# A change to a kernel

A Trainium2 kernel in raw Bass. Each change is traced through the code before it is run; then its result is given, and at the end why.

## The inputs

From the reference program:

~~~python
kernel_name = 'mk_adj_resnorm_d1_adj_64_b69400'
_drawn_inputs = setup_inputs
def setup_inputs(seed: int = 0):
    np.random.seed(seed)
    _w = jnp.asarray
    def _rec_inputs():
        import jax
        import jax.numpy as jnp
        _gk = jax.random.key(seed)
        x = -9.806e-05 + 1 * jax.random.normal(jax.random.fold_in(_gk, 1), (8192, 64), jnp.float32)
        _a = jax.random.bernoulli(jax.random.fold_in(_gk, 2), 0.000488281, (8192, 8192))
        _a = jnp.logical_or(_a, jnp.swapaxes(_a, -1, -2))
        _a = jnp.logical_or(_a, jnp.eye(8192, dtype=bool))
        adj = _a.astype(jnp.int32)
        return x, adj
    x, adj = _rec_inputs()
    def _L0_gnn_setup():
        import jax, jax.numpy as jnp
        import numpy as np
        ALPHA = 0.2
        NEG_BIG = -9000000000000000.0
        key = jax.random.key(seed)
        k1, k2, k3, k4, k5 = jax.random.split(key, 5)
        N, M, F_in, F_out = (8192, 8192, 64, 64)
        item_embs = jax.random.normal(k1, (N, F_in), dtype=jnp.float32)
        entity_embs = jax.random.normal(k2, (M, F_in), dtype=jnp.float32)
        adj = jax.random.randint(k3, (N, M), 0, 2, dtype=jnp.int32)
        W = jax.random.normal(k4, (F_in, F_out), dtype=jnp.float32)
        a = jax.random.normal(k5, (2 * F_out, 1), dtype=jnp.float32)
        return {'item_embs': item_embs, 'entity_embs': entity_embs, 'adj': adj, 'W': W, 'a': a}
    _L0_gnn_all = _L0_gnn_setup()
    _L0_gnn_in = {k: v for k, v in _L0_gnn_all.items() if k in ('entity_embs', 'W', 'a', )}
    del _L0_gnn_all
    return {
        "x": x,
        "adj": adj,
        "L0_gnn_entity_embs": _L0_gnn_in["entity_embs"],
        "L0_gnn_W": _L0_gnn_in["W"],
        "L0_gnn_a": _L0_gnn_in["a"],
    }
def setup_inputs(seed=0):
    import zlib
    import numpy as np
    out = dict(_drawn_inputs(seed))
    spreads = {}
    factors = {}
    for name, (base, spread) in spreads.items():
        noise = np.random.default_rng([zlib.crc32(name.encode()), seed]).standard_normal(out[name].shape)
        drawn = base * np.exp(spread * noise) if base else spread * noise
        out[name] = jnp.asarray(drawn.astype(out[name].dtype))
    for name, factor in factors.items():
        out[name] = (out[name] * factor).astype(out[name].dtype)
    return out
~~~

## The kernel

This version passes the check below.

~~~python
from contextlib import ExitStack
import concourse.bass as bass
from concourse import mybir
ALU = mybir.AluOpType
ACT = mybir.ActivationFunctionType
AX_X = mybir.AxisListType.X
F32 = mybir.dt.float32
BF16 = mybir.dt.bfloat16
I32 = mybir.dt.int32
P = 128
ROWS_PER_SB = 512
RB = ROWS_PER_SB // P
GROUP_COLS = 2048
GT = GROUP_COLS // P
SLOTS = 6
EDGE = 2.0 ** -64
FROM_EDGE = 2.0 ** 64
NO_MAX = -3.0e38
ALPHA = 0.2
EPS = 1e-5
LEAD = 5
X_BUFS = 3
CYCLE = 3
ORDER = "ADADAADADA"
ITEMS = []
for _kind in ORDER:
    _first = sum(2 if k == "A" else 1 for k, _, _ in ITEMS)
    ITEMS.append((_kind, _first, sum(1 for k, _, _ in ITEMS if k == _kind)))
NI = len(ITEMS)
NA = ORDER.count("A")
ND = ORDER.count("D")
assert 2 * NA + ND == GT and NA % 2 == 0 and ND == RB
D_AT = [i for i, (k, _, _) in enumerate(ITEMS) if k == "D"]
SPREAD_S_AT, CLEAR_AT = 1, 8
def item_before(kind, nth, back):
    count = NA if kind == "A" else ND
    wrapped = (nth - back) % count
    where = [i for i, (k, _, q) in enumerate(ITEMS) if k == kind and q == wrapped][0]
    return where + NI * ((nth - back) // count)
def build_gat_layer(nc, x, adj, ent, W, a, out):
    N, M = adj.shape
    F = W.shape[0]
    FA = F + 1
    JT = M // P
    G = M // GROUP_COLS
    SB = N // ROWS_PER_SB
    assert W.shape[1] == F and N == SB * ROWS_PER_SB and M == G * GROUP_COLS
    with ExitStack() as ctx:
        def sb_t(name, shape, dt=F32):
            return ctx.enter_context(nc.sbuf_tensor(name, shape, dt))
        def sem(name):
            return ctx.enter_context(nc.semaphore(name))
        adj_in = sb_t("adj_in", [P, RB, GROUP_COLS], I32)
        mask = sb_t("mask", [P, SLOTS, RB, GROUP_COLS], BF16)
        t_row = sb_t("t_row", [P, M], BF16)
        ent_aug = sb_t("ent_aug", [P, JT, FA])
        probs_a = sb_t("probs_a", [P, 2, 2 * ROWS_PER_SB])
        probs_d = sb_t("probs_d", [P, 2, ROWS_PER_SB])
        s_row = sb_t("s_row", [P, 2, ROWS_PER_SB])
        x_sb = sb_t("x_sb", [P, X_BUFS, RB, F])
        t_col = sb_t("t_col", [P, JT])
        t_hi = sb_t("t_hi", [P, JT])
        t_lo = sb_t("t_lo", [P, JT])
        t_below = sb_t("t_below", [P, JT])
        t_ends_part = sb_t("t_ends_part", [P, 2])
        t_ends_col = sb_t("t_ends_col", [2, 1])
        t_ends_diag = sb_t("t_ends_diag", [2, 2])
        t_ends = sb_t("t_ends", [P, 2])
        t_ref = sb_t("t_ref", [P, 1])
        t_least = sb_t("t_least", [P, 1])
        t_shift = sb_t("t_shift", [P, 1])
        ident = sb_t("ident", [P, P])
        ident_bf = sb_t("ident_bf", [P, P], BF16)
        ones = sb_t("ones", [P, P])
        zeros_bf = sb_t("zeros_bf", [P, ROWS_PER_SB], BF16)
        w_in = sb_t("w_in", [F, F])
        w_t = sb_t("w_t", [F, F])
        a_in = sb_t("a_in", [F, 2])
        a_rep = sb_t("a_rep", [F, 2, P])
        wa = sb_t("wa", [P, 2, F])
        ent_sum = sb_t("ent_sum", [P, FA])
        diag = sb_t("diag", [P, 2, ROWS_PER_SB])
        v_diag = sb_t("v_diag", [P, 2, ROWS_PER_SB], BF16)
        s_col = sb_t("s_col", [P, RB])
        t_max_part = sb_t("t_max_part", [P, RB, G])
        t_max = sb_t("t_max", [P, RB])
        top = sb_t("top", [P, RB])
        guard = sb_t("guard", [P, RB])
        v_col = sb_t("v_col", [P, RB])
        no_edge = sb_t("no_edge", [P, 3, RB])
        dot_junk = sb_t("dot_junk", [P, RB, F])
        sums = sb_t("sums", [P, RB, FA])
        inv_den = sb_t("inv_den", [P, RB])
        h = sb_t("h", [P, RB, F])
        h_neg = sb_t("h_neg", [P, RB, F])
        y = sb_t("y", [P, RB, F])
        stat = sb_t("stat", [P, 6, RB])
        rstd_guess = sb_t("rstd_guess", [P, RB])
        minus_half = sb_t("minus_half", [P, RB])
        res = sb_t("res", [P, 2, RB, F])
        z_a = ctx.enter_context(nc.psum_tensor("z_a", [P, 2, 2 * ROWS_PER_SB], F32))
        z_d = ctx.enter_context(nc.psum_tensor("z_d", [P, 2, ROWS_PER_SB], F32))
        acc = ctx.enter_context(nc.psum_tensor("acc", [P, 2, 512], F32))
        small_in = sem("small_in")
        ent_in = sem("ent_in")
        x_in = sem("x_in")
        adj_arrived = [sem(f"adj_arrived{r}") for r in range(RB)]
        pool_done = sem("pool_done")
        consts_made = sem("consts_made")
        setup_pe = sem("setup_pe")
        setup_dve = sem("setup_dve")
        setup_self = sem("setup_self")
        t_diag_made = sem("t_diag_made")
        t_spread = sem("t_spread")
        t_row_made = sem("t_row_made")
        ent_summed = sem("ent_summed")
        banks_marked = sem("banks_marked")
        mask_made = sem("mask_made")
        max_made = sem("max_made")
        guard_made = sem("guard_made")
        s_spread = sem("s_spread")
        s_kept = sem("s_kept")
        s_made = sem("s_made")
        s_diag_made = sem("s_diag_made")
        guard_step = sem("guard_step")
        sums_step = sem("sums_step")
        center_step = sem("center_step")
        normalize_step = sem("normalize_step")
        var_made = sem("var_made")
        rstd_guessed = sem("rstd_guessed")
        z_a_written = sem("z_a_written")
        z_d_written = sem("z_d_written")
        z_masked = sem("z_masked")
        probs_made = sem("probs_made")
        probs_used = sem("probs_used")
        acc_done = sem("acc_done")
        acc_taken = sem("acc_taken")
        h_made = sem("h_made")
        elu_made = sem("elu_made")
        res_made = sem("res_made")
        out_done = sem("out_done")
        res_stored = sem("res_stored")
        x_tiles = x.rearrange("(s r p) f -> s p r f", r=RB, p=P)
        out_tiles = out.rearrange("(s r p) f -> s p r f", r=RB, p=P)
        scratch = mask[:, SLOTS - 1].bitcast(F32)
        scratch = scratch.rearrange("p r c -> p (r c)")[:, 0:JT * F].rearrange("p (t f) -> p t f", f=F)
        T_SPREADS = JT // RB
        assert (CYCLE * G) % SLOTS == 0 and CYCLE % X_BUFS == 0 and (SB - 4) % CYCLE == 0
        block = ctx.enter_context(nc.Block())
        def pick(tensor, index):
            names = " ".join("abc"[:len(tensor.shape) - 2])
            return tensor[:, bass.ds(index, 1)].rearrange(f"p o {names} -> p (o {names[0]}) {names[1:]}"
                                                          if names else "p o -> p o")
        def wait_apart(engine, *waits):
            values = [(signal, engine.to_reg(value)) for signal, value in waits]
            engine.wait_ge(pool_done, 3)
            for signal, value in values:
                engine.wait_ge(signal, value)
        @block.sync
        def _(sp):
            sp.dma_start(w_in[:], W).then_inc(small_in, 16)
            for c in range(2):
                sp.dma_start(a_in[:, c:c + 1], a[c * F:(c + 1) * F, :]).then_inc(small_in, 16)
            sp.dma_start(ent_aug[:, :, 0:F], ent.rearrange("(t p) f -> p t f", p=P)).then_inc(ent_in, 16)
            def load_group(s, g, fresh=False):
                n = s * G + g
                for r in range(RB):
                    if not fresh:
                        sp.wait_ge(max_made, n * RB + (r + 1 - RB))
                    sp.dma_start(adj_in[:, r, :],
                                 adj[bass.ds((s * RB + r) * P, P), bass.ds(g * GROUP_COLS, GROUP_COLS)]
                                 ).then_inc(adj_arrived[r], 16)
            def load_x(s):
                sp.dma_start(pick(x_sb, s % X_BUFS), x_tiles[bass.ds(s, 1)].rearrange("o p r f -> p (o r) f")
                             ).then_inc(x_in, 16)
            load_group(0, 0, fresh=True)
            sp.dma_start(x_sb[:, 0], x_tiles[0]).then_inc(x_in, 16)
            with sp.Fori(1, G) as g:
                load_group(0, g)
            with sp.Fori(1, X_BUFS) as s:
                with sp.Fori(0, G) as g:
                    load_group(s, g)
                wait_apart(sp, (x_in, s * 16))
                load_x(s)
            with sp.Fori(X_BUFS, SB) as s:
                with sp.Fori(0, G) as g:
                    load_group(s, g)
                wait_apart(sp, (x_in, s * 16), (res_made, s - (X_BUFS - 1)))
                load_x(s)
        @block.gpsimd
        def _(pool):
            nc.gpsimd.memset(ident[:], 0.0).then_inc(pool_done, 1)
            nc.gpsimd.memset(minus_half[:], -0.5).then_inc(pool_done, 1)
            pool.wait_ge(pool_done, 2)
            nc.gpsimd.affine_select(out=ident[:], in_=ident[:], compare_op=ALU.not_equal, fill=1.0, base=0,
                                    pattern=[[-1, P]], channel_multiplier=1).then_inc(pool_done, 1)
            pool.sem_inc(res_stored, 1)
            with pool.Fori(0, SB) as s:
                pool.wait_ge(var_made, s + 1)
                nc.gpsimd.tensor_tensor(rstd_guess[:], stat[:, 2, :], minus_half[:], ALU.pow
                                        ).then_inc(rstd_guessed, 1)
                pool.wait_ge(res_made, s + 1)
                pool.dma_start(out_tiles[bass.ds(s, 1)].rearrange("o p r f -> p (o r) f"),
                               pick(res, s % 2)).then_inc(out_done, 16)
                pool.wait_ge(out_done, s * 16 + 16)
                pool.sem_inc(res_stored, 1)
        @block.scalar
        def _(act):
            for q in range(T_SPREADS):
                act.wait_ge(t_spread, q + 1)
                nc.scalar.activation(t_row[:, q * ROWS_PER_SB:(q + 1) * ROWS_PER_SB], z_a[:, q % 2, 0:ROWS_PER_SB],
                                     ACT.Copy).then_inc(t_row_made, 1)
            def leaky(s, g, k):
                _, first, nth = ITEMS[k]
                n = s * G + g
                wait_apart(act, (probs_made, n * NI + (NI + item_before("A", nth, 2) + 1)))
                for u in range(2):
                    ins = nc.scalar.activation(z_a[:, nth % 2, u * ROWS_PER_SB:(u + 1) * ROWS_PER_SB],
                                               pick(s_row, s % 2), ACT.Relu,
                                               bias=t_hi[:, bass.ds(g * GT + (first + u), 1)])
                ins.then_inc(z_a_written, 1)
            def exponential(s, g, k):
                kind, first, nth = ITEMS[k]
                n = s * G + g
                wait_apart(act, (z_masked, n * NI + (SLOTS * NI + k + 1)),
                           (probs_used, n * NI + (NI + item_before(kind, nth, 2) + 1)))
                z, probs = (z_a, probs_a) if kind == "A" else (z_d, probs_d)
                for u in range(2 if kind == "A" else 1):
                    cols = slice(u * ROWS_PER_SB, (u + 1) * ROWS_PER_SB)
                    ins = nc.scalar.activation(probs[:, nth % 2, cols], z[:, nth % 2, cols], ACT.Exp,
                                               bias=t_lo[:, bass.ds(g * GT + (first + u), 1)])
                ins.then_inc(probs_made, 1)
            def group(s, g, following=None):
                for k in range(1, NI):
                    if ITEMS[k][0] == "A":
                        leaky(s, g, k)
                    exponential(s, g, k - 1)
                if following is not None:
                    leaky(*following, 0)
                exponential(s, g, NI - 1)
            def elu(s):
                act.wait_ge(h_made, s + 1)
                nc.scalar.activation(h_neg[:], h_neg[:], ACT.Exp).then_inc(elu_made, 1)
            def superblock(s, first=False, last=False):
                group(s, 0, (s, 1))
                if not first:
                    elu(s - 1)
                with act.Fori(1, G - 1) as g:
                    group(s, g, (s, g + 1))
                if last:
                    group(s, G - 1)
                else:
                    for k in range(1, NI):
                        if ITEMS[k][0] == "A":
                            leaky(s, G - 1, k)
                        exponential(s, G - 1, k - 1)
                    act.wait_ge(s_kept, s + 2)
                    leaky(s + 1, 0, 0)
                    exponential(s, G - 1, NI - 1)
            act.sem_inc(probs_made, NI)
            act.wait_ge(banks_marked, 1)
            act.wait_ge(s_kept, 1)
            leaky(0, 0, 0)
            superblock(0, first=True)
            with act.Fori(1, SB - 1) as s:
                superblock(s)
            superblock(SB - 1, last=True)
            elu(SB - 1)
        @block.tensor
        def _(pe):
            pe.wait_ge(small_in, 48)
            pe.wait_ge(consts_made, 1)
            pe.transpose(acc[0:F, 0, 0:F], w_in[:], ident[0:F, 0:F]).then_inc(setup_pe, 1)
            pe.wait_ge(setup_dve, 1)
            for c in range(2):
                mm = pe.matmul(acc[:, 0, c * F:(c + 1) * F], a_rep[:, c, :], w_t[:], start=True, stop=True)
            mm.then_inc(setup_pe, 1)
            pe.wait_ge(setup_dve, 4)
            pe.transpose(acc[0:2, 1, 0:P], t_ends_part[:], ident[:]).then_inc(setup_pe, 1)
            pe.wait_ge(setup_dve, 6)
            pe.matmul(acc[:, 1, 0:2], ones[0:2, :], t_ends_diag[:], start=True, stop=True).then_inc(setup_pe, 1)
            for q in range(T_SPREADS):
                pe.wait_ge(t_diag_made, q + 1)
                if q >= 2:
                    pe.wait_ge(t_row_made, q - 1)
                pe.matmul(z_a[:, q % 2, 0:ROWS_PER_SB], ones[:], diag[:, q % 2, :], start=True, stop=True
                          ).then_inc(t_spread, 1)
            for t in range(JT):
                mm = pe.matmul(acc[:, 0, 0:FA], ones[:], ent_aug[:, t, :], start=(t == 0), stop=(t == JT - 1))
            mm.then_inc(ent_summed, 1)
            pe.wait_ge(t_row_made, T_SPREADS)
            for half in range(2):
                for b in range(2):
                    pe.matmul(z_a[:, half, b * ROWS_PER_SB:(b + 1) * ROWS_PER_SB], zeros_bf[:, 0:P], zeros_bf[:],
                              start=True, stop=True)
                mm = pe.matmul(z_d[:, half, :], zeros_bf[:, 0:P], zeros_bf[:], start=True, stop=True)
            mm.then_inc(banks_marked, 1)
            def add_mask(s, g, k, parity):
                kind, first, nth = ITEMS[k]
                n = s * G + g
                if kind == "A":
                    pe.wait_ge(z_a_written, n * NA + (nth + 1))
                    banks = [z_a[:, nth % 2, 0:ROWS_PER_SB], z_a[:, nth % 2, ROWS_PER_SB:2 * ROWS_PER_SB]]
                else:
                    pe.wait_ge(z_d_written, n * ND + (nth + 1))
                    banks = [z_d[:, nth % 2, :]]
                slot = pick(mask, n % SLOTS)
                for u, z in enumerate(banks):
                    for r in range(RB):
                        mm = pe.matmul(z[:, r * P:(r + 1) * P], slot[:, r, (first + u) * P:(first + u + 1) * P],
                                       v_diag[:, parity, r * P:(r + 1) * P],
                                       start=False, stop=True, skip_group_check=True)
                mm.then_inc(z_masked, 1)
            def weigh(s, g, k, parity):
                kind, first, nth = ITEMS[k]
                n = s * G + g
                pe.wait_ge(probs_made, n * NI + (NI + k + 1))
                for u in range(2 if kind == "A" else 1):
                    for r in range(RB):
                        c = (u * RB + r) * P
                        lhs = probs_a[:, nth % 2, c:c + P] if kind == "A" else probs_d[:, nth % 2, c:c + P]
                        mm = pe.matmul(acc[:, parity, r * FA:(r + 1) * FA], lhs, pick(ent_aug, g * GT + (first + u)),
                                       start=False, stop=True, skip_group_check=True)
                mm.then_inc(probs_used, 1)
            def spread_s(s, parity):
                pe.wait_ge(s_diag_made, s + 1)
                pe.matmul(acc[:, parity, :], ones[:], diag[:, 0, :], start=True, stop=True).then_inc(s_spread, 1)
            def clear_acc(s, parity):
                pe.wait_ge(s_kept, s + 1)
                pe.matmul(acc[:, parity, 0:RB * FA], zeros_bf[:, 0:P], zeros_bf[:, 0:RB * FA], start=True, stop=True)
            def superblock(s, parity, last=False):
                with pe.Fori(0, G - 1) as g:
                    for k in range(1, NI):
                        add_mask(s, g, k, parity)
                        weigh(s, g, k - 1, parity)
                    add_mask(s, g + 1, 0, parity)
                    weigh(s, g, NI - 1, parity)
                for k in range(1, NI):
                    add_mask(s, G - 1, k, parity)
                    weigh(s, G - 1, k - 1, parity)
                    if not last and k == SPREAD_S_AT:
                        spread_s(s + 1, 1 - parity)
                    if not last and k == CLEAR_AT:
                        clear_acc(s + 1, 1 - parity)
                if not last:
                    pe.wait_ge(guard_made, s + 2)
                    add_mask(s + 1, 0, 0, 1 - parity)
                weigh(s, G - 1, NI - 1, parity)
            pe.sem_inc(z_masked, SLOTS * NI)
            pe.sem_inc(probs_used, NI)
            spread_s(0, 0)
            clear_acc(0, 0)
            pe.wait_ge(guard_made, 1)
            add_mask(0, 0, 0, 0)
            superblock(0, 0)
            with pe.Fori(1, SB - 1, 2) as s:
                superblock(s, 1)
                superblock(s + 1, 0)
            superblock(SB - 1, 1, last=True)
        @block.vector
        def _(dve):
            nc.vector.memset(ones[:], 1.0).then_inc(setup_self, 1)
            nc.vector.memset(zeros_bf[:], 0.0).then_inc(setup_self, 1)
            nc.vector.memset(ent_aug[:, :, F:FA], 1.0).then_inc(setup_self, 1)
            dve.wait_ge(pool_done, 3)
            nc.vector.tensor_copy(ident_bf[:], ident[:]).then_inc(setup_self, 1)
            dve.wait_ge(setup_self, 4)
            dve.sem_inc(consts_made, 1)
            dve.wait_ge(small_in, 48)
            for c in range(2):
                nc.vector.tensor_scalar(a_rep[:, c, :], ones[0:F, :], a_in[:, c:c + 1], None, ALU.mult
                                        ).then_inc(setup_self, 1)
            dve.wait_ge(setup_pe, 1)
            dve.wait_ge(setup_self, 6)
            nc.vector.tensor_copy(w_t[:], acc[0:F, 0, 0:F]).then_inc(setup_dve, 1)
            dve.wait_ge(setup_pe, 2)
            nc.vector.tensor_copy(wa[:].rearrange("p c f -> p (c f)"), acc[:, 0, 0:2 * F]).then_inc(setup_dve, 1)
            dve.wait_ge(ent_in, 16)
            dve.wait_ge(setup_dve, 2)
            nc.vector.tensor_tensor(scratch, ent_aug[:, :, 0:F],
                                    wa[:, 1:2, :].broadcast_to([P, JT, F]), ALU.mult).then_inc(setup_dve, 1)
            dve.wait_ge(setup_dve, 3)
            nc.vector.tensor_reduce(t_col[:], scratch, AX_X, ALU.add).then_inc(setup_self, 1)
            dve.wait_ge(setup_self, 7)
            nc.vector.tensor_scalar(t_hi[:], t_col[:], 1.0 - ALPHA, None, ALU.mult)
            nc.vector.tensor_scalar(t_below[:], t_col[:], -1.0, None, ALU.mult).then_inc(setup_self, 1)
            nc.vector.tensor_reduce(t_ends_part[:, 0:1], t_col[:], AX_X, ALU.max)
            dve.wait_ge(setup_self, 8)
            nc.vector.tensor_reduce(t_ends_part[:, 1:2], t_below[:], AX_X, ALU.max).then_inc(setup_dve, 1)
            dve.wait_ge(setup_pe, 3)
            nc.vector.tensor_reduce(t_ends_col[:], acc[0:2, 1, 0:P], AX_X, ALU.max).then_inc(setup_dve, 1)
            dve.wait_ge(setup_dve, 5)
            nc.vector.tensor_scalar(t_ends_diag[:], ident[0:2, 0:2], t_ends_col[:], None, ALU.mult
                                    ).then_inc(setup_dve, 1)
            dve.wait_ge(setup_pe, 4)
            nc.vector.tensor_copy(t_ends[:], acc[:, 1, 0:2]).then_inc(setup_self, 1)
            dve.wait_ge(setup_self, 9)
            nc.vector.tensor_scalar(t_ref[:], t_ends[:, 0:1], 1.0, None, ALU.add)
            nc.vector.tensor_scalar(t_shift[:], t_ends[:, 1:2], ALPHA, 1.0, ALU.mult, ALU.add).then_inc(setup_self, 1)
            dve.wait_ge(setup_self, 10)
            nc.vector.tensor_scalar(t_below[:], t_col[:], t_ref[:], None, ALU.subtract).then_inc(setup_self, 1)
            nc.vector.tensor_scalar(t_lo[:], t_col[:], ALPHA, t_shift[:], ALU.mult, ALU.add)
            nc.vector.tensor_tensor(t_least[:], t_ends[:, 1:2], t_ref[:], ALU.add).then_inc(setup_self, 1)
            dve.wait_ge(setup_self, 12)
            nc.vector.tensor_scalar(t_least[:], t_least[:], -EDGE, None, ALU.mult).then_inc(setup_self, 1)
            for q in range(T_SPREADS):
                if q >= 2:
                    dve.wait_ge(t_spread, q - 1)
                for c in range(RB):
                    ins = nc.vector.tensor_scalar(diag[:, q % 2, c * P:(c + 1) * P], ident[:],
                                                  t_below[:, RB * q + c:RB * q + c + 1], None, ALU.mult)
                ins.then_inc(t_diag_made, 1)
            dve.wait_ge(ent_summed, 1)
            nc.vector.tensor_copy(ent_sum[:], acc[:, 0, 0:FA]).then_inc(setup_self, 1)
            dve.wait_ge(setup_self, 14)
            dve.wait_ge(t_row_made, T_SPREADS)
            def make_mask(s, phase, g, r):
                n = s * G + g
                dve.wait_ge(adj_arrived[r], n * 16 + 16)
                dve.wait_ge(z_masked, n * NI + NI)
                nc.vector.tensor_scalar(mask[:, (phase * G + g) % SLOTS, r, :], adj_in[:, r, :], 0.0, EDGE,
                                        ALU.is_le, ALU.max).then_inc(mask_made, 1)
            def find_max(s, phase, g, r):
                wait_apart(dve, (mask_made, (s * G + g) * RB + (r + 1)))
                spent = adj_in[:, r, :].bitcast(BF16)[:, 0:GROUP_COLS]
                nc.vector.tensor_tensor_reduce(spent, mask[:, (phase * G + g) % SLOTS, r, :],
                                               t_row[:, g * GROUP_COLS:(g + 1) * GROUP_COLS],
                                               1.0, NO_MAX, ALU.mult, ALU.max,
                                               t_max_part[:, r, g:g + 1]).then_inc(max_made, 1)
            def leaky(s, g, nth, fresh=False):
                first = ITEMS[D_AT[nth]][1]
                if not fresh:
                    dve.wait_ge(probs_made, (s * G + g) * NI + (NI + item_before("D", nth, 2) + 1))
                nc.vector.tensor_scalar(z_d[:, nth % 2, :], pick(s_row, s % 2),
                                        t_hi[:, bass.ds(g * GT + first, 1)], 0.0, ALU.add, ALU.max
                                        ).then_inc(z_d_written, 1)
            def chain(signal, rounds_done, steps):
                taken = []
                def then(ins):
                    taken.append(1)
                    assert len(taken) <= steps
                    ins.then_inc(signal, 1)
                    dve.wait_ge(signal, rounds_done * steps + len(taken))
                return then
            def make_s(s, phase):
                wait_apart(dve, (x_in, s * 16 + 16))
                xs = x_sb[:, phase % X_BUFS]
                for r in range(RB):
                    ins = nc.vector.tensor_tensor_reduce(dot_junk[:, r, :], xs[:, r, :], wa[:, 0, :], 1.0, 0.0,
                                                         ALU.mult, ALU.add, s_col[:, r:r + 1])
                ins.then_inc(s_made, 1)
                dve.wait_ge(s_made, s + 1)
                for r in range(RB):
                    ins = nc.vector.tensor_scalar(diag[:, 0, r * P:(r + 1) * P], ident[:], s_col[:, r:r + 1],
                                                  1.0 - ALPHA, ALU.mult, ALU.mult)
                ins.then_inc(s_diag_made, 1)
            def make_guard(s):
                then = chain(guard_step, s, 6)
                dve.wait_ge(max_made, s * (G * RB) + G * RB)
                then(nc.vector.tensor_reduce(t_max[:], t_max_part[:], AX_X, ALU.max))
                nc.vector.tensor_scalar(pick(no_edge, s % 3), t_max[:], -0.5, None, ALU.is_lt)
                then(nc.vector.tensor_scalar(top[:], t_max[:], t_least[:], FROM_EDGE, ALU.max, ALU.mult))
                then(nc.vector.scalar_tensor_tensor(out=top[:], in0=top[:], scalar=t_ref[:], in1=s_col[:],
                                                    op0=ALU.add, op1=ALU.add))
                then(nc.vector.scalar_tensor_tensor(out=guard[:], in0=top[:], scalar=ALPHA, in1=top[:],
                                                    op0=ALU.mult, op1=ALU.max))
                then(nc.vector.scalar_tensor_tensor(out=v_col[:], in0=s_col[:], scalar=ALPHA, in1=guard[:],
                                                    op0=ALU.mult, op1=ALU.subtract))
                then(nc.vector.tensor_scalar(v_col[:], v_col[:], t_shift[:], -1.0, ALU.subtract, ALU.min))
                for r in range(RB):
                    ins = nc.vector.tensor_scalar(pick(v_diag, s % 2)[:, r * P:(r + 1) * P],
                                                  ident_bf[:], v_col[:, r:r + 1], FROM_EDGE, ALU.mult, ALU.mult)
                ins.then_inc(guard_made, 1)
            def keep_s(s):
                dve.wait_ge(s_spread, s + 1)
                nc.vector.tensor_copy(pick(s_row, s % 2), pick(acc, s % 2)).then_inc(s_kept, 1)
                dve.wait_ge(s_kept, s + 1)
            def take_sums(s):
                then = chain(sums_step, s, 2)
                xs = pick(x_sb, s % X_BUFS)
                ne = pick(no_edge, s % 3)
                acc_rb = pick(acc, s % 2)[:, 0:RB * FA].rearrange("p (r f) -> p r f", r=RB)
                dve.wait_ge(probs_used, s * (G * NI) + (G * NI + NI))
                for r in range(RB):
                    ins = nc.vector.scalar_tensor_tensor(out=sums[:, r, :], in0=ent_sum[:], scalar=ne[:, r:r + 1],
                                                         in1=acc_rb[:, r, :], op0=ALU.mult, op1=ALU.add)
                ins.then_inc(acc_taken, 1)
                dve.wait_ge(acc_taken, s + 1)
                then(nc.vector.reciprocal(inv_den[:], sums[:, :, F]))
                for r in range(RB):
                    ins = nc.vector.scalar_tensor_tensor(out=h[:, r, :], in0=sums[:, r, 0:F], scalar=inv_den[:, r:r + 1],
                                                         in1=xs[:, r, :], op0=ALU.mult, op1=ALU.add)
                then(ins)
                nc.vector.tensor_scalar(h_neg[:], h[:], 0.0, None, ALU.min).then_inc(h_made, 1)
            def center(s):
                then = chain(center_step, s, 6)
                xs = pick(x_sb, s % X_BUFS)
                mean, ss = stat[:, 0, :], stat[:, 1, :]
                then(nc.vector.tensor_scalar(y[:], h[:], 0.0, -1.0, ALU.max, ALU.add))
                then(nc.vector.tensor_tensor(y[:], y[:], xs, ALU.add))
                dve.wait_ge(elu_made, s + 1)
                then(nc.vector.tensor_tensor(y[:], y[:], h_neg[:], ALU.add))
                then(nc.vector.tensor_reduce(ss, y[:], AX_X, ALU.add))
                then(nc.vector.tensor_scalar(mean, ss, 1.0 / F, None, ALU.mult))
                for r in range(RB):
                    ins = nc.vector.tensor_scalar(y[:, r, :], y[:, r, :], mean[:, r:r + 1], None, ALU.subtract)
                then(ins)
            def normalize(s):
                then = chain(normalize_step, s, 5)
                ss, var, half, g2, rstd = (stat[:, q, :] for q in range(1, 6))
                for r in range(RB):
                    ins = nc.vector.tensor_tensor_reduce(dot_junk[:, r, :], y[:, r, :], y[:, r, :], 1.0, 0.0,
                                                         ALU.mult, ALU.add, ss[:, r:r + 1])
                then(ins)
                nc.vector.tensor_scalar(var, ss, 1.0 / F, EPS, ALU.mult, ALU.add).then_inc(var_made, 1)
                dve.wait_ge(rstd_guessed, s + 1)
                then(nc.vector.tensor_tensor(g2, rstd_guess[:], rstd_guess[:], ALU.mult))
                then(nc.vector.tensor_tensor(half, g2, var, ALU.mult))
                then(nc.vector.tensor_scalar(half, half, -0.5, 1.5, ALU.mult, ALU.add))
                then(nc.vector.tensor_tensor(rstd, half, rstd_guess[:], ALU.mult))
                dve.wait_ge(res_stored, s + 1)
                for r in range(RB):
                    ins = nc.vector.tensor_scalar(pick(res, s % 2)[:, r, :], y[:, r, :], rstd[:, r:r + 1], None, ALU.mult)
                ins.then_inc(res_made, 1)
            def group(s, g, made, extra, last=False):
                for r in range(RB):
                    if made:
                        make_mask(*made, r)
                    if r < RB - 2:
                        leaky(s, g, r + 2)
                    elif g < G - 1:
                        leaky(s, g + 1, r - (RB - 2))
                    elif not last:
                        leaky(s + 1, 0, r - (RB - 2))
                    if made:
                        find_max(*made, r)
                    for stage in extra.get((g, r), []):
                        stage()
            def superblock(s, phase, first=False, ahead=2):
                following = (phase + 1) % CYCLE
                extra = {}
                def at(g, r, stage):
                    extra.setdefault((g, r), []).append(stage)
                if not first:
                    at(0, 1, lambda: take_sums(s - 1))
                    at(1, 1, lambda: center(s - 1))
                    at(1, 3, lambda: normalize(s - 1))
                if ahead:
                    at(2, 1, lambda: make_s(s + 1, following))
                    at(2, 3, lambda: make_guard(s + 1))
                    at(3, 1, lambda: keep_s(s + 1))
                for g in range(G):
                    if g < G - 1:
                        made = (s + 1, following, g + 1) if ahead else None
                    else:
                        made = (s + 2, (phase + 2) % CYCLE, 0) if ahead > 1 else None
                    if first and g == 0:
                        group(s, g, (s + 1, following, 0), extra)
                        for r in range(RB):
                            make_mask(*made, r)
                            find_max(*made, r)
                    else:
                        group(s, g, made, extra, last=not ahead)
            for g in range(G):
                for r in range(RB):
                    make_mask(0, 0, g, r)
                    find_max(0, 0, g, r)
            make_s(0, 0)
            make_guard(0)
            keep_s(0)
            for nth in range(2):
                leaky(0, 0, nth, fresh=True)
            superblock(0, 0, first=True)
            with dve.Fori(1, SB - 3, CYCLE) as s:
                for c in range(CYCLE):
                    superblock(s + c, (1 + c) % CYCLE)
            superblock(SB - 3, (SB - 3) % CYCLE)
            superblock(SB - 2, (SB - 2) % CYCLE, ahead=1)
            superblock(SB - 1, (SB - 1) % CYCLE, ahead=0)
            take_sums(SB - 1)
            center(SB - 1)
            normalize(SB - 1)
def kernel(**inputs):
    import numpy as _np
    import concourse.bacc as _bacc
    from concourse.bass_utils import run_bass_kernel_spmd as _run
    names = ["x", "adj", "L0_gnn_entity_embs", "L0_gnn_W", "L0_gnn_a"]
    nc = _bacc.Bacc("TRN2", target_bir_lowering=False, num_devices=1)
    arrays, args = {}, []
    for name in names:
        v = _np.ascontiguousarray(inputs[name])
        arrays[f"in_{name}"] = v
        args.append(nc.dram_tensor(f"in_{name}", v.shape, mybir.dt.from_np(v.dtype), kind="ExternalInput").ap())
    out = nc.dram_tensor("out", inputs["x"].shape, F32, kind="ExternalOutput").ap()
    build_gat_layer(nc, *args, out)
    return _run(nc, [arrays], core_ids=[0]).results[0]["out"]
~~~

## The check

Each version is built for the chip and then run in the instruction-level simulator with its race detector on. The run must end, and the outputs must be finite and agree with the reference within bounds. A version can fail by a data race, a semaphore race, a deadlock, NaN or inf, wrong values, a read of memory that it has not written, or a refusal by the build. The simulator fills memory that was never written with NaN and refuses most reads of bytes that still belong to an earlier tile. The race detector takes semaphore waits and drains, with what follows from them, as order. Queue order serves between TensorE's matmuls and transposes, except in the row-tile case below; on another engine it does not order a compute instruction's write after an earlier compute instruction's read, whatever the distance. It also counts as data races, when nothing orders them, two engines on one PSUM bank and 32-partition quadrant, reads included; two matmuls from different row tiles of one tiling mode into one bank and quadrant; and two Pool instructions in which different Q7 cores both read or both write the same 16 partitions, the cores being counted from each operand's start partition. A wait on an engine's compute instruction covers its earlier compute instructions. Most reads of SBUF or PSUM bytes last written under another tensor's name are refused, padding included.

## Change 1, to the kernel above

~~~diff
--- before.py
+++ after.py
@@ -30,8 +30,10 @@
 NA = ORDER.count("A")
 ND = ORDER.count("D")
 assert 2 * NA + ND == GT and NA % 2 == 0 and ND == RB
+A_AT = [i for i, (k, _, _) in enumerate(ITEMS) if k == "A"]
 D_AT = [i for i, (k, _, _) in enumerate(ITEMS) if k == "D"]
-SPREAD_S_AT, CLEAR_AT = 1, 8
+SPREAD_S_AT, CLEAR_AT = 0, 7
+AHEAD = 2
 def item_before(kind, nth, back):
     count = NA if kind == "A" else ND
     wrapped = (nth - back) % count
@@ -231,13 +233,14 @@
                                                bias=t_lo[:, bass.ds(g * GT + (first + u), 1)])
                 ins.then_inc(probs_made, 1)
             def group(s, g, following=None):
-                for k in range(1, NI):
+                for k in range(NI):
                     if ITEMS[k][0] == "A":
-                        leaky(s, g, k)
-                    exponential(s, g, k - 1)
-                if following is not None:
-                    leaky(*following, 0)
-                exponential(s, g, NI - 1)
+                        nxt = [i for i in A_AT if i > k]
+                        if nxt:
+                            leaky(s, g, nxt[0])
+                        elif following is not None:
+                            leaky(*following, 0)
+                    exponential(s, g, k)
             def elu(s):
                 act.wait_ge(h_made, s + 1)
                 nc.scalar.activation(h_neg[:], h_neg[:], ACT.Exp).then_inc(elu_made, 1)
@@ -250,13 +253,8 @@
                 if last:
                     group(s, G - 1)
                 else:
-                    for k in range(1, NI):
-                        if ITEMS[k][0] == "A":
-                            leaky(s, G - 1, k)
-                        exponential(s, G - 1, k - 1)
                     act.wait_ge(s_kept, s + 2)
-                    leaky(s + 1, 0, 0)
-                    exponential(s, G - 1, NI - 1)
+                    group(s, G - 1, (s + 1, 0))
             act.sem_inc(probs_made, NI)
             act.wait_ge(banks_marked, 1)
             act.wait_ge(s_kept, 1)
@@ -330,28 +328,31 @@
                 pe.matmul(acc[:, parity, 0:RB * FA], zeros_bf[:, 0:P], zeros_bf[:, 0:RB * FA], start=True, stop=True)
             def superblock(s, parity, last=False):
                 with pe.Fori(0, G - 1) as g:
-                    for k in range(1, NI):
-                        add_mask(s, g, k, parity)
-                        weigh(s, g, k - 1, parity)
-                    add_mask(s, g + 1, 0, parity)
-                    weigh(s, g, NI - 1, parity)
-                for k in range(1, NI):
-                    add_mask(s, G - 1, k, parity)
-                    weigh(s, G - 1, k - 1, parity)
+                    for k in range(NI):
+                        if k + AHEAD < NI:
+                            add_mask(s, g, k + AHEAD, parity)
+                        else:
+                            add_mask(s, g + 1, k + AHEAD - NI, parity)
+                        weigh(s, g, k, parity)
+                for k in range(NI):
+                    if k + AHEAD < NI:
+                        add_mask(s, G - 1, k + AHEAD, parity)
+                    elif not last:
+                        if k + AHEAD == NI:
+                            pe.wait_ge(guard_made, s + 2)
+                        add_mask(s + 1, 0, k + AHEAD - NI, 1 - parity)
+                    weigh(s, G - 1, k, parity)
                     if not last and k == SPREAD_S_AT:
                         spread_s(s + 1, 1 - parity)
                     if not last and k == CLEAR_AT:
                         clear_acc(s + 1, 1 - parity)
-                if not last:
-                    pe.wait_ge(guard_made, s + 2)
-                    add_mask(s + 1, 0, 0, 1 - parity)
-                weigh(s, G - 1, NI - 1, parity)
             pe.sem_inc(z_masked, SLOTS * NI)
             pe.sem_inc(probs_used, NI)
             spread_s(0, 0)
             clear_acc(0, 0)
             pe.wait_ge(guard_made, 1)
-            add_mask(0, 0, 0, 0)
+            for k in range(AHEAD):
+                add_mask(0, 0, k, 0)
             superblock(0, 0)
             with pe.Fori(1, SB - 1, 2) as s:
                 superblock(s, 1)
~~~

### Trace

**Step 1. Inventory, hunk by hunk.**
- Constants: `A_AT` is added, `SPREAD_S_AT, CLEAR_AT` goes from 1, 8 to 0, 7, and `AHEAD = 2` is new.
- ScalarE `group`: the loop now runs `k` over all of NI. Before the exponential of an A item it issues the leaky of the next A item. Touches `z_a` halves, `z_a_written`, `probs_made`.
- ScalarE `superblock`: the hand-unrolled last group is removed. `act.wait_ge(s_kept, s + 2)` now stands before `group(s, G - 1, (s + 1, 0))`.
- TensorE `superblock`: `add_mask` runs two items ahead of `weigh`. The `guard_made` wait, `spread_s` and `clear_acc` are placed by the new indices. Touches `z_a`, `z_d`, `acc`, `z_masked`, `probs_used`, `s_spread`.
- TensorE prologue: two `add_mask` calls instead of one.

**Step 2. Constants by hand.** `ORDER = "ADADAADADA"` gives A at 0, 2, 4, 5, 7, 9 and D at 1, 3, 6, 8, with NI=10, NA=6, ND=4. G = 8192/2048 = 4, SB = 16. `A_AT` is built from the same `ITEMS` tuples as `D_AT`, so nothing undefined is named.

**Step 3. ScalarE order inside one group.** The new stream, with L for leaky and E for exponential, is: L2 E0 E1 L4 E2 E3 L5 E4 L7 E5 E6 L9 E7 E8 L0' E9, where L0' belongs to the following group. Does any L wait for an E that comes later on the same engine? L waits `probs_made` through `item_before("A", nth, 2)`:
- L2 (nth 1) needs E9 of the previous group, or the initial `sem_inc(probs_made, NI)`.
- L4 (nth 2) needs E0, L5 (nth 3) needs E2, L7 (nth 4) needs E4.
- L9 (nth 5) needs E5, L0' needs E7.

Each needed E stands earlier in the stream. The same wait orders the write of a `z_a` half after the Exp that read it, so there is no write-after-read gap here.

**Step 4. TensorE against ScalarE inside a middle group.** TensorE now runs M2 W0 M3 W1 M4 W2 M5 W3 M6 W4 M7 W5 M8 W6 M9 W7 M0' W8 M1' W9, with M for `add_mask` and W for `weigh`. Is there a cycle?
- M2 needs L2, which precedes E0. W0 needs E0, which needs M0, issued earlier.
- M4 needs L4, which follows E1. E1 needs M1 and W6 of the previous group, both earlier.
- M5 needs L5, after E3, which needs M3 and the previous W8.
- M7 needs L7, after E4, which needs M4 and W0.
- M9 needs L9, after E6, which needs M6 and W1.
- M0' needs L0', after E8, which needs M8 and W3.
- M1' is a D item. VectorE's `leaky(s, g + 1, 0)` waits for E6 of this group.

No cycle exists as long as ScalarE goes straight from one group into the next. TensorE is stricter than before: each M must pass before the W of two items back, as M2 before W0.

**Step 5. Prologue.** `add_mask(0, 0, 1, 0)` waits `z_d_written` ≥ 1, which VectorE's `leaky(0, 0, 0, fresh=True)` gives after `keep_s(0)`. M0 waits `z_a_written` ≥ 1, which ScalarE's `leaky(0, 0, 0)` gives after `s_kept` ≥ 1. `spread_s(0, 0)` precedes both on TensorE and hangs only on `s_diag_made`. The prologue runs.

**Step 6. Mask slots.** `make_mask` waits `z_masked` ≥ n·10+10. The initial 60 makes that the complete masking of group n−6, whose last M is issued before W7 of that group. Masking earlier only releases the slot sooner, after the matmuls that read it. The masks of superblock 0 are complete before `guard_made` 1, because `make_guard(0)` waits for `max_made` 16. This closes.

**Step 7. The moved `s_kept` wait.** In the old text ScalarE issued L and E0 to E8 of group G−1 first, and only then waited for `s_kept`. Now the wait is ahead of everything in `group(s, G - 1, ...)`. Who raises `s_kept` to s+2? Take s=0, where the value is 2.
- `keep_s(1)` on VectorE, placed by `at(3, 1, ...)`, increments after `dve.wait_ge(s_spread, s + 1)`, which for that call is `s_spread` ≥ 2.
- `s_spread` reaches 1 in the prologue's `spread_s(0, 0)`. The second increment is `spread_s(1, 1)`, inside the loop of group G−1=3, after `weigh(s, G - 1, k, parity)` with k = `SPREAD_S_AT` = 0.
- Before that point TensorE must pass `add_mask(0, 3, 2, 0)` and `weigh(0, 3, 0, 0)`.

Does ScalarE supply those two before its wait? Group 2 runs as `group(0, 2, (0, 3))` and ends with L0 of group 3 and E9 of group 2. Then ScalarE stops at `s_kept` ≥ 2.
- `add_mask(0, 3, 2, 0)` waits `z_a_written` ≥ n·NA+nth+1 = 3·6+2 = 20. ScalarE has made 18 for groups 0 to 2 plus one for L0 of group 3, so 19. The twentieth is L2 in `group(0, 3, ...)`, behind the wait.
- Even past that, `weigh(0, 3, 0, 0)` waits `probs_made` ≥ 3·10+10+1 = 41, while ScalarE has given 10+30 = 40.

The circle is ScalarE waiting on VectorE's `keep_s(1)`, which waits on TensorE's `spread_s(1, 1)`, which stands behind a wait on ScalarE's L2 of group 3. The new `SPREAD_S_AT = 0` puts the spread after the same W0 as before, so it does not break the circle.

**Step 8. Could another instruction break the circle?** `z_a_written` is incremented only by ScalarE's `leaky`, `s_kept` only by `keep_s`, and `s_spread` only by `spread_s`. `act.sem_inc` touches only `probs_made`, once. The `last` branch that avoids the wait is taken only for superblock 15, so superblock 0 meets the wait. Nothing frees it.

**Step 9. Remaining places.** The `guard_made` wait at k=8 comes before M0' with the other parity. `make_guard(s + 1)` runs at VectorE's g=2, r=3, so that wait would be satisfiable. `clear_acc` after W7 waits for `s_kept`, which is again only the blocked chain. TensorE never reaches either of them. Operands and shapes are those of the old calls.

**Step 10. Weighing.** In groups 0 to 2 of superblock 0 no unordered access was found. The cycle of step 7 does not depend on timing and is met at the first entry into group 3. The forecast is a hang, with ScalarE held at `s_kept`, VectorE at `s_spread` and TensorE at `z_a_written`.

Verdict before the run: it deadlocks (chance of passing: 2 in 100).

### Result

The version deadlocked.

~~~text
DeadlockException: Deadlock detected!
simulate(): machine quiescent with 42 timeline(s) still parked — deadlock:
  core 0 I-2762: parked on SemWait { wait: SyncWait { sync_type: semaphore, id: 130, ant_name: Some("z_a_written"), wait_mode: sem_ge_imm, wait_value: Some(20), wait_reg: None }, receive_overhead_ns: 29 }
  core 0 I-300: parked on SemWait { wait: SyncWait { sync_type: semaphore, id: 128, ant_name: Some("var_made"), wait_mode: sem_ge_reg, wait_value: None, wait_reg: Some("Pool_tmp_297") }, receive_overhead_ns: 35 }
  core 0 I-6920: parked on SemWait { wait: SyncWait { sync_type: semaphore, id: 133, ant_name: Some("probs_made"), wait_mode: sem_ge_imm, wait_value: Some(42), wait_reg: None }, receive_overhead_ns: 7 }
~~~

## Trying a fix

Step 7 found it: `z_a_written` 20 is TensorE at `add_mask(0, 3, 2, 0)`. The 42 on `probs_made` is VectorE's `leaky(0, 3, 2)`, waiting for E1, before `keep_s(1)`. `var_made` is Pool, downstream. The moved `s_kept` wait must guard only L0'.

~~~diff
--- before.py
+++ after.py
@@ -233,5 +233,5 @@
                                                bias=t_lo[:, bass.ds(g * GT + (first + u), 1)])
                 ins.then_inc(probs_made, 1)
-            def group(s, g, following=None):
+            def group(s, g, following=None, kept=None):
                 for k in range(NI):
                     if ITEMS[k][0] == "A":
@@ -240,4 +240,6 @@
                             leaky(s, g, nxt[0])
                         elif following is not None:
+                            if kept is not None:
+                                act.wait_ge(s_kept, kept)
                             leaky(*following, 0)
                     exponential(s, g, k)
@@ -254,6 +256,5 @@
                     group(s, G - 1)
                 else:
-                    act.wait_ge(s_kept, s + 2)
-                    group(s, G - 1, (s + 1, 0))
+                    group(s, G - 1, (s + 1, 0), kept=s + 2)
             act.sem_inc(probs_made, NI)
             act.wait_ge(banks_marked, 1)
~~~

ScalarE now issues L2 through E8 of group 3 before waiting. E1 and E3 let VectorE reach `keep_s(1)`, and W0 lets TensorE reach `spread_s(1, 1)`, so `s_kept` becomes 2 without L0' or E9. The wait still precedes the first read of the new `s_row`. No count or space total changes. The remaining risk is a fault in the later superblocks that the hang hid; the recounted waits at `clear_acc`, M0' and M1' all close. Chance of passing: 92 in 100.

The patched version passed the check.

The pass confirms that moving the wait down to just before L0' of the next superblock breaks the cycle, and that the waits behind group 3 close in the later superblocks. The wait does not hold back L0' alone: E9 of group 3 follows it on the same queue. The patch cures the fault. It puts the `s_kept` wait back where the kernel had it before the change, between E8 and L0', and keeps the lookahead and both new index constants. The last-superblock branch needs no mend, as it has no such wait. The patched version was not run on a chip.

## Why change 1 failed

The rule comes from the code: a wait on an in-order queue must not stand ahead of work that its own signal needs. Before the change, ScalarE waited for `s_kept` only after E8 of the last group, so L2, E0, E1 and E3 were already out.

A chip would hang too (not run); the Trainium skill's debugging page lists unsatisfiable semaphore waits as a cause of hangs.

The trace in hindsight. Step 7 decided it: its values 2, 20 and 41 against 19 and 40 recount correctly, and the circle through `s_spread` is a real dependency.

Step 10 is false in "VectorE at `s_spread`": VectorE stops earlier, in `leaky(0, 3, 2)`, before reaching `keep_s(1)`. Step 7 left out this second, shorter circle through VectorE alone.

The orders in steps 3 and 4 recount correctly, and step 4 had confined its claim to ScalarE going straight between groups. The patched version keeps the lookahead of two and passes, so in the simulator those orders do not deadlock.

To carry over. When a wait is hoisted ahead of a block of work on an in-order queue, trace its signal back through every engine and check that nothing on that path needs an increment from the block now behind the wait.
